# A change to a kernel

A Trainium2 kernel in raw Bass for eight cores. Each change is traced through the code before it is run; then its result is given, and at the end why.

## The inputs

From the reference program:

~~~python
kernel_name = 'mk_seq_preln_d1_jaxref_1024_80472a'
def setup_inputs(seed: int = 0):
    np.random.seed(seed)
    _w = jnp.asarray
    def _L0_attn_setup():
        import jax, jax.numpy as jnp
        import numpy as np
        B, S, D, H, DH, FF = (4, 4096, 1024, 16, 64, 4096)
        EPS = 1e-06
        def _layer_norm(x, g, b):
            m = jnp.mean(x, axis=-1, keepdims=True)
            v = jnp.mean(jnp.square(x - m), axis=-1, keepdims=True)
            return (x - m) * jax.lax.rsqrt(v + 1e-05) * g + b
        key = jax.random.key(seed)
        ks = jax.random.split(key, 8)
        s = 0.02
        return {'src': jax.random.normal(ks[0], (B, S, D), dtype=jnp.float32), 'Wq': jax.random.normal(ks[1], (D, H * DH), dtype=jnp.float32) * s, 'bq': jnp.zeros((H * DH,), jnp.float32), 'Wk': jax.random.normal(ks[2], (D, H * DH), dtype=jnp.float32) * s, 'bk': jnp.zeros((H * DH,), jnp.float32), 'Wv': jax.random.normal(ks[3], (D, H * DH), dtype=jnp.float32) * s, 'bv': jnp.zeros((H * DH,), jnp.float32), 'Wo': jax.random.normal(ks[4], (H * DH, D), dtype=jnp.float32) * s, 'bo': jnp.zeros((D,), jnp.float32), 'W1': jax.random.normal(ks[5], (D, FF), dtype=jnp.float32) * s, 'b1': jnp.zeros((FF,), jnp.float32), 'W2': jax.random.normal(ks[6], (FF, D), dtype=jnp.float32) * s, 'b2': jnp.zeros((D,), jnp.float32), 'g1': jnp.ones((D,), jnp.float32), 'be1': jnp.zeros((D,), jnp.float32), 'g2': jnp.ones((D,), jnp.float32), 'be2': jnp.zeros((D,), jnp.float32)}
    _L0_attn_in = _L0_attn_setup()
    def _L0_ffn_setup():
        import jax, jax.numpy as jnp
        import numpy as np
        R = 64
        key = jax.random.key(seed)
        k1, k2, k3 = jax.random.split(key, 3)
        B, S, D_IN, D_OUT = (8, 4096, 1024, 1024)
        x = jax.random.normal(k1, (B, S, D_IN), dtype=jnp.float32)
        weight = jax.random.normal(k2, (D_OUT, D_IN), dtype=jnp.float32) * (1.0 / np.sqrt(D_IN))
        disha = jax.random.normal(k3, (R, D_OUT), dtype=jnp.float32) * 0.01
        return {'x': x, 'weight': weight, 'disha': disha}
    _L0_ffn_in = _L0_ffn_setup()
    _d = {
        "L0_attn_src": _L0_attn_in["src"],
        "L0_attn_Wq": _L0_attn_in["Wq"],
        "L0_attn_bq": _L0_attn_in["bq"],
        "L0_attn_Wk": _L0_attn_in["Wk"],
        "L0_attn_bk": _L0_attn_in["bk"],
        "L0_attn_Wv": _L0_attn_in["Wv"],
        "L0_attn_bv": _L0_attn_in["bv"],
        "L0_attn_Wo": _L0_attn_in["Wo"],
        "L0_attn_bo": _L0_attn_in["bo"],
        "L0_attn_W1": _L0_attn_in["W1"],
        "L0_attn_b1": _L0_attn_in["b1"],
        "L0_attn_W2": _L0_attn_in["W2"],
        "L0_attn_b2": _L0_attn_in["b2"],
        "L0_attn_g1": _L0_attn_in["g1"],
        "L0_attn_be1": _L0_attn_in["be1"],
        "L0_attn_g2": _L0_attn_in["g2"],
        "L0_attn_be2": _L0_attn_in["be2"],
        "L0_ffn_weight": _L0_ffn_in["weight"],
        "L0_ffn_disha": _L0_ffn_in["disha"],
    }
    _x0 = _d["L0_attn_src"]
    _d["L0_attn_src"] = jax.random.normal(jax.random.fold_in(jax.random.key(seed), 1), (8, 4096, 1024), dtype=_x0.dtype)
    del _x0
    return _d
~~~

## The kernel

This version passes the check below. Parts that the changes do not touch are left out, as marked.

~~~python
import contextlib
import numpy as np
import ml_dtypes
import concourse.bass as bass
import concourse.mybir as mybir
from concourse.bass_utils import run_bass_kernel_spmd
F32 = mybir.dt.float32
BF16 = mybir.dt.bfloat16
U8 = mybir.dt.uint8
AF = mybir.ActivationFunctionType
ALU = mybir.AluOpType
S, D, P, T, H, DH, FF = 4096, 1024, 128, 32, 16, 64, 4096
NCH = D // P
NFCH = FF // P
NSUP = T // 2
LAG = 5
HALF = 512
# ... lines 18 to 20 left out
def build_nc():
# ... lines 22 to 44 left out
    out_d = nc.dram_tensor("out", [S, D], F32, kind="ExternalOutput").ap()
# ... lines 46 to 49 left out
    with es:
# ... lines 51 to 54 left out
        def VB(off, n):
            return av[:, off:off + 2 * n].bitcast(BF16)
        def chunks(v):
            return v.rearrange("p (c s) -> p c s", c=NCH)
        w2_v = [VB(2048 * c, D) for c in range(NFCH)]
        REG = [65536 + 16384 * r for r in range(6)]
        w1_v = [chunks(VB(REG[j], NCH * D)) for j in range(4)]
        m_v = chunks(VB(REG[4], NCH * D))
        wf_v = chunks(VB(REG[5], NCH * D))
        wk_v = chunks(VB(REG[1], NCH * D))
        wv_v = chunks(VB(REG[4], NCH * D))
        wq_v = chunks(VB(REG[5], NCH * D))
        wo_v = chunks(VB(REG[2], NCH * D))
        W = 163840
        srcT = [chunks(VB(REG[3], NCH * 512)), chunks(VB(REG[3] + 8192, NCH * 512))]
        xbuf = [VF(W, D), VF(W + 4096, D)]
        zf = VF(W + 8192, D)
        kacc = VF(W + 12288, D)
        xbst = VF(W + 16384, D)
        be2b = VF(W + 20480, D)
        kbf = [VB(W + 24576, D), VB(W + 26624, D)]
        vbf = [VB(W + 28672, D), VB(W + 30720, D)]
        srcbf = [VB(W + 32768, D), VB(W + 34816, D)]
        kahi, kalo = srcbf
        bq1b = VF(W + 36864, D)
        zfq = VF(W + 40960, D)
        bqs, shareb = VB(2048 * 29, D), VB(W + 50688, P)
        bqt = VF(2048 * 14, D)
        qn = [VB(2048 * 30, D), VB(2048 * 31, D)]
        bk1b = VF(W + 45056, D)
        ebf = VB(W + 51200, D)
        eqs, eqj = VB(W + 53248, D), VB(W + 32768, D)
        xe = [VF(2048 * (16 + 2 * k), D) for k in range(6)]
        kx = [VB(2048 * 28, D), VB(2048 * 29, D)]
        zf1, ebf1 = VF(2048 * 14, D), VB(2048 * 30, D)
        slot = [VF(W + 4096 * k, D) for k in range(6)]
        g1b, be1b = VF(W + 24576, D), VF(W + 28672, D)
        bob = VB(W + 57344, D)
        nb = VB(W + 34816, D)
        g2b = VF(W + 36864, D)
        dsh2 = g2b
        x1T = [chunks(VB(W + 45056, NCH * 256)), chunks(VB(W + 40960, NCH * 256))]
        hT = [VB(W + 49152 + 512 * k, 256) for k in range(3)]
        qf = [VB(W + 51200, D), VB(W + 53248, D)]
# ... lines 99 to 104 stand in the diff
        kvz = VB(W + 55296, D)
        hL = [VB(b + 512 * k, 256) for b in (W + 45056, W + 51200, W + 57344) for k in range(8)]
        nbL = [nb, b2b]
        nTL = [chunks(VB(W + 28672, D)), chunks(VB(W + 24576, D))]
        o = W + 61440
        identb = VB(o, P)
        onesb = VB(o + 256, P)
        b1c = VF(o + 512, NFCH)
        mrc = VF(o + 640, 2 * T).rearrange("p (k t) -> p k t", k=2)
        m0c, r0c = VF(o + 640, T), VF(o + 768, T)
        nm0c = VF(o + 896, T)
        nmu = [VF(o + 1024 + 4 * k, 1) for k in range(2)]
        nma = [VF(o + 1032 + 4 * k, 1) for k in range(2)]
        bvc = VF(o + 1088, NCH)
        zh = [VF(o + 1536 + 64 * k, H) for k in range(2)]
        bnst = [VF(o + 1152 + 48 * k, 12).rearrange("p (k n) -> p k n", k=2) for k in range(6)]
        mvu = [VF(o + 1440 + 8 * k, 2) for k in range(2)]
        mvt = [VF(o + 1456 + 8 * k, 2) for k in range(2)]
        mvx = [VF(o + 1472 + 8 * k, 2) for k in range(2)]
        ru = [VF(o + 1488 + 4 * k, 1) for k in range(2)]
        rt = [VF(o + 1496 + 4 * k, 1) for k in range(2)]
        rx = [VF(o + 1504 + 4 * k, 1) for k in range(2)]
        ec, km1, mhc = [VF(o + 1512 + 4 * k, 1) for k in range(3)]
        nc.const_aps.register(F32, EPS_LN, ec[:, 0:1])
        nc.const_aps.register(F32, -1.0, km1[:, 0:1])
        psY = es.enter_context(nc.psum_tensor("psY", [P, 2048], F32))
        psH = es.enter_context(nc.psum_tensor("psH", [P, 1024], F32))
        psS = es.enter_context(nc.psum_tensor("psS", [P, 1024], F32))
        psK, psV = psY[:, 0:1024], psY[:, 1024:2048]
        ybank = [psY[:, 512 * k:512 * (k + 1)] for k in range(4)]
        hbank = [psH[:, 0:256], psH[:, 512:768]]
        sbank = [psS[:, 0:512], psS[:, 512:1024]]
        sbf = [psS.ap().bitcast(BF16)[:, 1024 * k:1024 * (k + 1)] for k in range(2)]
        hbf = [psH.ap().bitcast(BF16)[:, 1024 * k:1024 * (k + 1)] for k in range(2)]
        psT = sbf[1]
        def sema(name):
            return es.enter_context(nc.semaphore(name))
# ... lines 142 to 155 left out
        s_out = [sema("out0"), sema("out1")]
        s_tr = [sema("srcT0"), sema("srcT1")]
        s_tx, s_tn = [sema("x1T0"), sema("x1T1")], [sema("nT0"), sema("nT1")]
# ... lines 159 to 171 left out
        b_src, b_bo, b_at, b_t, b_bnt, b_mvt, b_rt = (sema("b_src"), sema("b_bo"), sema("b_at"),
                                                      sema("b_t"), sema("b_bnt"), sema("b_mvt"),
# ... lines 174 to 179 left out
        b_u, b_bnu, b_mvu, b_ru, b_gu, b_xa = (sema("b_u"), sema("b_bnu"), sema("b_mvu"),
                                               sema("b_ru"), sema("b_gu"), sema("b_xa"))
        b_bnx, b_mvx, b_rx, b_n, b_tn, b_nT, b_wf, b_o = (
            sema("b_bnx"), sema("b_mvx"), sema("b_rx"), sema("b_n"), sema("b_tn"), sema("b_nT"),
            sema("b_wf"), sema("b_o"))
        e_cen, e_tn, e_nT, s_oe = sema("e_cen"), sema("e_tn"), sema("e_nT"), sema("oe_out")
        b_ws, b_et, b_eu, b_ex = sema("b_ws"), sema("b_et"), sema("b_eu"), sema("b_ex")
        def home(j, sub):
            return slot[2 * (j % 3) + sub]
        def side(j):
            if j == NSUP - 1:
                return slot[2 * ((j + 1) % 3) + 1]
            return slot[2 * ((j + 2) % 3) + 1]
        def q_raw(j, sub):
            if j < 2:
                return slot[5].bitcast(BF16)[:, sub * D:(sub + 1) * D]
            return qf[1] if sub == 0 else home(j, 1).bitcast(BF16)[:, 0:D]
        def k_bank(t):
            return [psK, psV, psH.ap(), psK][t] if t < 4 else psK
        def v_bank(t):
            return [psV, psH.ap(), psK, psV][t] if t < 4 else psV
# ... lines 201 to 223 left out
        def sync_a(sy):
# ... lines 225 to 238 left out
            def src_turn(t):
                g, lo = t // 4, (t % 4) * P
# ... lines 241 to 243 left out
                sy.dma_start_transpose(srcT[g % 2][:, :, lo:lo + P], srcbf[t % 2][:, :]
# ... lines 245 to 277 left out
        def pool_a(gp):
            def k_sum(t):
# ... lines 280 to 282 left out
                else:
                    gp.wait_ge(a_ks, t)
                    gp.tensor_tensor(kacc[:, :], kacc[:, :], k_buf(t)[:, :],
                                     ALU.add).then_inc(a_ks, 1)
# ... lines 287 to 331 left out
        def act_a(sc):
# ... lines 333 to 350 left out
            def evac(t):
                g, lo = t // 4, (t % 4) * P
                sc.wait_ge(a_tr, t + 1)
                sc.activation(srcT[g % 2][:, :, lo:lo + P], chunks(psT), AF.Copy).then_inc(a_ev, 1)
# ... lines 355 to 364 left out
            sc.activation(rx[0][:, :], ec[:, :], AF.Exp)
# ... lines 366 to 399 left out
        def q_in(v, t):
# ... lines 401 to 405 left out
            v.tensor_tensor(zfq[:, :], psS[:, :], bq1b[:, :], ALU.add).then_inc(a_qz, 1)
# ... lines 407 to 434 left out
        def last_prep(v):
            v.memset(kvz[:, :], 0.0).then_inc(f_mem, 1)
            v.wait_ge(a_rstd, T)
            v.scalar_tensor_tensor(nm0c[:, :], m0c[:, :], -1.0, r0c[:, :], ALU.mult,
                                   ALU.mult).then_inc(f_nm, 1)
# ... lines 440 to 445 left out
        def dve_a(v):
            def stats(t):
# ... lines 448 to 455 left out
                if t >= 8:
# ... lines 457 to 459 left out
                    v.tensor_scalar(nmu[p][:, :], m0c[:, t:t + 1], -1.0, None,
                                    ALU.mult).then_inc(a_nmu, 1)
            def norm(t):
# ... lines 463 to 465 left out
                v.tensor_scalar(srcbf[t % 2][:, :], x_buf(t)[:, :], m0c[:, t:t + 1],
                                r0c[:, t:t + 1], ALU.subtract, ALU.mult).then_inc(a_src, 1)
            def x_be2(t):
# ... lines 469 to 474 left out
                v.tensor_tensor(xbst[:, :] if t >= 8 else x_buf(t)[:, :], x_buf(t)[:, :],
                                be2b[:, :], ALU.add).then_inc(a_xb, 1)
            def k_in(t):
# ... lines 478 to 484 left out
                v.tensor_tensor(z_buf(t)[:, :], k_bank(t), bk1b[:, :], ALU.add).then_inc(a_z, 1)
# ... lines 486 to 502 left out
            v.tensor_scalar(bk1b[:, :], bk1b[:, :], 1.0, None, ALU.add).then_inc(a_mem, 1)
# ... lines 504 to 526 left out
            v.tensor_scalar(bq1b[:, :], bq1b[:, :], 1.0, None, ALU.add).then_inc(a_bq, 1)
# ... lines 528 to 544 left out
        def q_half(te, t, nh):
            g, lo = t // 4, (t % 4) * P
# ... lines 547 to 560 left out
            bank = q_bank(t)[:, nh * HALF:(nh + 1) * HALF]
            for w in range(NCH):
                ii = te.matmul(bank, srcT[g % 2][:, w, lo:lo + P],
                               wq_v[:, w, nh * HALF:(nh + 1) * HALF], start=(w == 0),
                               stop=(w == NCH - 1 and not late))
            if late:
                ii = te.matmul(bank, shareb[:, :], bqs[:, nh * HALF:(nh + 1) * HALF], start=False,
# ... lines 568 to 573 left out
        def kv_sum(te, t):
            te.wait_ge(a_kb, t + 1)
            te.wait_ge(a_vb, t + 1)
            for c in range(NCH):
                ii = te.matmul(psH[:, c * P:(c + 1) * P], vbf[t % 2][:, c * P:(c + 1) * P],
# ... lines 579 to 581 left out
        def pe_a(te):
# ... lines 583 to 592 left out
            def proj(t, ps, wgt, done):
                lo = (t % 4) * P
                for w in range(NCH):
                    for nh in range(2):
                        ii = te.matmul(ps[:, nh * 512:(nh + 1) * 512],
                                       srcT[(t // 4) % 2][:, w, lo:lo + P],
# ... lines 599 to 601 left out
            def part(t, w, ps, wgt, done):
# ... lines 603 to 611 left out
            for w in range(NCH):
# ... lines 613 to 615 left out
                part(0, w, k_bank(0), wk_v, a_k)
                if w == 1:
                    te.wait_ge(a_ev, 2)
                    part(1, 0, k_bank(1), wk_v, a_k)
                if w >= 1:
                    part(1, w, k_bank(1), wk_v, a_k)
                if w == 3:
                    src_tr(2)
                if w == 5:
                    te.wait_ge(a_ev, 3)
                    for u in range(5):
                        part(2, u, k_bank(2), wk_v, a_k)
                if w >= 5:
                    part(2, w, k_bank(2), wk_v, a_k)
# ... lines 630 to 635 left out
            for w in range(NCH):
                te.wait_ge(s_wv[w], 16)
                part(0, w, v_bank(0), wv_v, a_v)
                part(1, w, v_bank(1), wv_v, a_v)
# ... lines 640 to 665 left out
        def x_in(sy, j, sub):
            sy.dma_start(home(j, sub)[:, :], x_d[(2 * j + sub) * P:(2 * j + sub + 1) * P, :]
                         ).then_inc(s_xs[sub], 16)
        def src_norm(sc, j, sub):
            t = 2 * j + sub
            sc.wait_ge(s_xs[sub], 16 * (j + 1))
            sc.activation(home(j, sub)[:, :], home(j, sub)[:, :], AF.Identity,
                          bias=nm0c[:, t:t + 1], scale=r0c[:, t:t + 1]).then_inc(b_src, 1)
        def bo_add(gp, j, sub):
            gp.wait_ge(b_src, 2 * j + sub + 1)
            gp.tensor_tensor(home(j, sub)[:, :], home(j, sub)[:, :], bob[:, :],
                             ALU.add).then_inc(b_bo, 1)
        def attn(te, j, sub, nh, bank):
            for c in range(NCH):
# ... lines 680 to 683 left out
                ii = te.matmul(bank, qT[sub][:, c, :],
                               m_v[:, c, nh * HALF:(nh + 1) * HALF], start=(c == 0),
                               stop=(c == NCH - 1))
            ii.then_inc(b_at, 1)
        def t_add(v, j, sub, nh, bank):
            half = home(j, sub)[:, nh * HALF:(nh + 1) * HALF]
            v.wait_ge(b_at, 4 * j + 2 * sub + nh + 1)
            v.wait_ge(b_bo, 2 * j + sub + 1)
            v.tensor_tensor(half, bank, half, ALU.add).then_inc(b_t, 1)
        def t_stats(v, j, sub):
            n = 2 * j + sub + 1
            v.wait_ge(b_t, 2 * n)
            v.bn_stats(bnst[sub][:, 0, :], home(j, sub)[:, 0:512])
            v.bn_stats(bnst[sub][:, 1, :], home(j, sub)[:, 512:1024]).then_inc(b_bnt, 1)
            v.wait_ge(b_bnt, n)
            v.bn_aggr(mvt[sub][:, :], bnst[sub][:, :, :]).then_inc(b_mvt, 1)
        def t_rstd(gp, j, sub):
            gp.wait_ge(b_mvt, 2 * j + sub + 1)
            gp.tensor_scalar(rt[sub][:, :], mvt[sub][:, 1:2], EPS_LN, None,
                             ALU.add).then_inc(b_et, 1)
            gp.wait_ge(b_et, 2 * j + sub + 1)
            gp.tensor_tensor(rt[sub][:, :], rt[sub][:, :], mhc[:, :], ALU.pow).then_inc(b_rt, 1)
        def x1(v, j, sub):
            n, hm = 2 * j + sub + 1, home(j, sub)
            v.wait_ge(b_mvt, n)
            v.scalar_tensor_tensor(hm[:, :], hm[:, :], mvt[sub][:, 0:1], g1b[:, :], ALU.subtract,
                                   ALU.mult).then_inc(b_gt, 1)
            v.wait_ge(b_gt, n)
            v.wait_ge(b_rt, n)
            v.scalar_tensor_tensor(hm[:, :], hm[:, :], rt[sub][:, 0:1], be1b[:, :], ALU.mult,
                                   ALU.add).then_inc(b_x1, 1)
        def x1_cast(sc, j, sub):
            sc.wait_ge(b_x1, 2 * j + sub + 1)
            if j >= 2:
                if sub == 1:
                    sc.wait_ge(s_tx[0], 16 * (j - 1))
                else:
                    sc.wait_ge(s_tn[1], 16 * (j - 1))
            elif 2 * j + sub >= 1:
                sc.wait_ge(b_tx, 2 * j + sub)
            sc.activation(nb[:, :], home(j, sub)[:, :], AF.Copy).then_inc(b_x1b, 1)
        def b2_add(gp, j, sub):
            gp.wait_ge(b_x1b, 2 * j + sub + 1)
            gp.wait_ge(b_x1, 2 * j + sub + 1)
            gp.tensor_tensor(home(j, sub)[:, :], home(j, sub)[:, :], b2b[:, :],
                             ALU.add).then_inc(b_b2, 1)
        def x1_turn(sy, j, sub):
            sy.wait_ge(b_x1b, 2 * j + sub + 1)
            sy.wait_ge(b_h, NFCH * (j - 1))
            sy.dma_start_transpose(x1T[j % 2][:, :, sub * P:(sub + 1) * P], nb[:, :]
# ... lines 734 to 742 stand in the diff
                ii = te.transpose(bank[:, c * P:(c + 1) * P], nb[:, c * P:(c + 1) * P],
                                  identb[:, :])
            ii.then_inc(b_tx, 1)
        def x1_out(sc, j, sub, bank):
            sc.wait_ge(b_tx, 2 * j + sub + 1)
            if j == 1:
                sc.wait_ge(b_qh, 4)
            sc.activation(x1T[j % 2][:, :, sub * P:(sub + 1) * P], chunks(bank),
                          AF.Copy).then_inc(b_xT, 1)
        def q_load(sy, j, sub):
            sy.dma_start(q_raw(j, sub)[:, :], q_d[2 * j + sub]).then_inc(s_qn[sub], 16)
        def q_turn(sy, j, sub):
            sy.wait_ge(b_qh, 2 * j + sub + 1)
            if sub == 1:
                sy.wait_ge(s_qt[0], 16 * (j - 1))
            sy.dma_start_transpose(qT[sub][:, :, :], q_raw(j, sub)[:, :]).then_inc(s_qt[sub], 16)
        def q_tr(te, j, sub):
            te.wait_ge(b_qh, 2 * j + sub + 1)
            if sub == 0:
                te.wait_ge(a_qt, T - 4 if j == 0 else T - 1)
            for c in range(NCH):
                ii = te.transpose(sbf[sub][:, c * P:(c + 1) * P],
                                  q_raw(j, sub)[:, c * P:(c + 1) * P], identb[:, :])
            ii.then_inc(b_qtr, 1)
        def q_tr_out(sc, j, sub):
            sc.wait_ge(b_qtr, 2 * j + sub + 1)
            if j == 1:
                sc.wait_ge(b_at, 2 * sub + 2)
            sc.activation(qT[sub][:, :, :], chunks(sbf[sub]), AF.Copy).then_inc(b_qT, 1)
        def q_den(v, j, sub, k, n, prod):
            v.tensor_reduce(zh[sub][:, k:k + n], prod.rearrange("p (h d) -> p h d", d=DH),
                            mybir.AxisListType.X, ALU.add).then_inc(b_den, 1)
        def q_scale(v, j, sub, done):
            n, q = 2 * j + sub + 1, q_raw(j, sub)
            v.wait_ge(b_den, done)
            v.tensor_scalar(zh[sub][:, :], zh[sub][:, :], EPS_Z, None, ALU.add).then_inc(b_de, 1)
# ... lines 779 to 783 left out
            v.tensor_tensor(qh, qh, zb, ALU.mult).then_inc(b_qh, 1)
        def q_tile(v, j, sub):
            v.wait_ge(s_qn[sub], 16 * (j + 1))
            q = q_raw(j, sub)
            if j == 1:
# ... lines 789 to 792 left out
                v.tensor_tensor(pr1[:, :], q[:, :], ksr[:, :], ALU.mult).then_inc(b_pr, 1)
# ... lines 794 to 796 left out
            else:
                n = 4 * (j - 2) + 2 * sub
                top = home(j, 1)[:, HALF:D]
# ... lines 800 to 802 left out
                else:
                    v.wait_ge(s_out[1], 16 * (j - 2))
                if sub == 1:
                    v.wait_ge(b_den, 4 + n)
                for h in range(2):
# ... lines 808 to 811 left out
                    v.tensor_tensor(prod[h], q[:, h * HALF:(h + 1) * HALF],
                                    ksr[:, h * HALF:(h + 1) * HALF], ALU.mult).then_inc(b_pr, 1)
# ... lines 814 to 819 left out
        def u_add(v, j, k):
            half = home(j, k // 2)[:, (k % 2) * HALF:(k % 2 + 1) * HALF]
            v.wait_ge(b_yd, 4 * j + k + 1)
            v.wait_ge(b_b2, 2 * j + k // 2 + 1)
            v.tensor_tensor(half, ybank[k], half, ALU.add).then_inc(b_u, 1)
        def u_stats(v, j, sub):
            n = 2 * j + sub + 1
            v.wait_ge(b_u, 2 * n)
            v.bn_stats(bnst[2 + sub][:, 0, :], home(j, sub)[:, 0:512])
            v.bn_stats(bnst[2 + sub][:, 1, :], home(j, sub)[:, 512:1024]).then_inc(b_bnu, 1)
            v.wait_ge(b_bnu, n)
            v.bn_aggr(mvu[sub][:, :], bnst[2 + sub][:, :, :]).then_inc(b_mvu, 1)
        def u_rstd(gp, j, sub):
            gp.wait_ge(b_mvu, 2 * j + sub + 1)
            gp.tensor_scalar(ru[sub][:, :], mvu[sub][:, 1:2], EPS_LN, None,
                             ALU.add).then_inc(b_eu, 1)
            gp.wait_ge(b_eu, 2 * j + sub + 1)
            gp.tensor_tensor(ru[sub][:, :], ru[sub][:, :], mhc[:, :], ALU.pow).then_inc(b_ru, 1)
        def u_gain(v, j, sub):
            hm = home(j, sub)
# ... lines 840 to 842 left out
            v.scalar_tensor_tensor(hm[:, :], hm[:, :], mvu[sub][:, 0:1], g2b[:, :], ALU.subtract,
                                   ALU.mult).then_inc(b_gu, 1)
        def xa(v, j, sub):
            n, hm = 2 * j + sub + 1, home(j, sub)
            v.wait_ge(b_gu, n)
            v.wait_ge(b_ru, n)
            v.wait_ge(s_xb, 16 * n)
            v.scalar_tensor_tensor(hm[:, :], hm[:, :], ru[sub][:, 0:1], side(j)[:, :], ALU.mult,
                                   ALU.add).then_inc(b_xa, 1)
            v.wait_ge(b_xa, n)
            v.bn_stats(bnst[4 + sub][:, 0, :], hm[:, 0:512])
            v.bn_stats(bnst[4 + sub][:, 1, :], hm[:, 512:1024]).then_inc(b_bnx, 1)
            v.wait_ge(b_bnx, n)
            v.bn_aggr(mvx[sub][:, :], bnst[4 + sub][:, :, :]).then_inc(b_mvx, 1)
        def x_rstd(gp, j, sub):
            gp.wait_ge(b_mvx, 2 * j + sub + 1)
            gp.tensor_scalar(rx[sub][:, :], mvx[sub][:, 1:2], EPS_LN, None,
                             ALU.add).then_inc(b_ex, 1)
            gp.wait_ge(b_ex, 2 * j + sub + 1)
            gp.tensor_tensor(rx[sub][:, :], rx[sub][:, :], mhc[:, :], ALU.pow).then_inc(b_rx, 1)
        def n_norm(v, j, sub):
            n = 2 * j + sub + 1
            v.wait_ge(b_rx, n)
            if sub == 1:
                v.wait_ge(s_tn[0], 16 * (j + 1))
            elif j == 0:
                v.wait_ge(b_tx, 4)
            else:
                v.wait_ge(s_tx[1], 16 * j)
            v.tensor_scalar(nb[:, :], home(j, sub)[:, :], mvx[sub][:, 0:1], rx[sub][:, 0:1],
# ... lines 873 to 880 stand in the diff
            half = home(j, sub)[:, nh * HALF:(nh + 1) * HALF]
            v.wait_ge(b_wf, 4 * j + 2 * sub + nh + 1)
            v.tensor_tensor(half, bank, half, ALU.add).then_inc(b_o, 1)
        def o_store(sy, j, sub):
            t = 2 * j + sub
            sy.wait_ge(b_o, 2 * t + 2)
            sy.dma_start(out_d[t * P:(t + 1) * P, :], home(j, sub)[:, :]).then_inc(s_out[sub], 16)
        mpair = [psH.ap(), psK]
        zring = [slot[4][:, 0:HALF], slot[4][:, HALF:D], nTf]
        M_DVE = [5, 7]
        M_ACT = [c for c in range(NCH) if c not in M_DVE]
        def m_done(eng, c):
            if c in M_ACT:
                eng.wait_ge(f_me, M_ACT.index(c) + 1)
            else:
                eng.wait_ge(f_md, M_DVE.index(c) + 1)
        def wf_in(sy, h):
            c, lo = h // 2, HALF * (h % 2)
            sy.dma_start(zring[h % 3], wf_d[c * P:(c + 1) * P, lo:lo + HALF]
                         ).then_inc(s_wf[h % 3], 16)
        def sync_f(sy):
            sy.wait_ge(a_src, T)
            sy.wait_ge(a_xb, T)
            x_in(sy, 0, 0)
            x_in(sy, 0, 1)
            for sub in range(2):
# ... lines 907 to 932 left out
        def pool_f(gp):
# ... lines 934 to 944 left out
            for sub in range(2):
                gp.wait_ge(s_qn[sub], 16)
                gp.tensor_tensor((pr0, pr0b)[sub][:, :], q_raw(0, sub)[:, :], ksr[:, :],
                                 ALU.mult).then_inc(f_pr, 1)
# ... lines 949 to 982 left out
        def dve_f(v):
# ... lines 984 to 986 left out
            kvp, kzp, ztmp, ksp = chunks(psH), chunks(kvz), chunks(zf), chunks(psK)
# ... lines 988 to 990 left out
            for r in range(2):
# ... lines 992 to 994 left out
                v.tensor_tensor(ztmp[x:y, :, x:y], ksp[x:y, :, x:y], bb, ALU.mult).then_inc(f_kv, 1)
            v.wait_ge(f_mem, 1)
            v.wait_ge(a_kv, T)
            for r in range(2):
                x, y = r * DH, (r + 1) * DH
                v.wait_ge(f_kv, r + 1)
                v.tensor_tensor(kzp[x:y, :, x:y], kvp[x:y, :, x:y], ztmp[x:y, :, x:y],
                                ALU.add).then_inc(f_kvz, 1)
# ... lines 1003 to 1013 left out
            t_add(v, 0, 0, 0, psH[:, 0:HALF])
            t_add(v, 0, 0, 1, psH[:, HALF:D])
            t_stats(v, 0, 0)
            t_add(v, 0, 1, 0, ybank[0])
            t_add(v, 0, 1, 1, ybank[1])
# ... lines 1019 to 1021 left out
            hm, n = home(0, 1), 2
            v.wait_ge(b_mvt, n)
            v.scalar_tensor_tensor(hm[:, :], hm[:, :], mvt[1][:, 0:1], g1b[:, :], ALU.subtract,
                                   ALU.mult).then_inc(b_gt, 1)
# ... lines 1026 to 1028 left out
            v.scalar_tensor_tensor(nb[:, :], hm[:, :], rt[1][:, 0:1], be1b[:, :], ALU.mult,
                                   ALU.add).then_inc(b_x1b, 1)
            q_out(v, T - 2)
            v.scalar_tensor_tensor(hm[:, :], hm[:, :], rt[1][:, 0:1], be1b[:, :], ALU.mult,
                                   ALU.add).then_inc(b_x1, 1)
        def pe_f(te):
            def m_proj(c):
# ... lines 1036 to 1042 left out
                for nh in range(2):
                    ii = te.matmul(mpair[c % 2][:, nh * HALF:(nh + 1) * HALF],
                                   kvz[:, c * P:(c + 1) * P],
                                   wo_v[:, c, nh * HALF:(nh + 1) * HALF], start=True, stop=True)
                ii.then_inc(f_m, 1)
            def attn_00(nh):
# ... lines 1049 to 1052 left out
                for c in range(NCH):
                    ii = te.matmul(psH[:, nh * HALF:(nh + 1) * HALF], qT[0][:, c, :],
                                   m_v[:, c, nh * HALF:(nh + 1) * HALF],
# ... lines 1056 to 1062 left out
            for part in sums:
                if part is kbf[1]:
                    te.wait_ge(a_kb, T)
                for nh in range(2):
                    ii = te.matmul(psK[:, nh * 512:(nh + 1) * 512], onesb[:, :],
                                   part[:, nh * 512:(nh + 1) * 512], start=(part is kahi),
                                   stop=(part is kbf[1]))
# ... lines 1070 to 1086 left out
            attn(te, 0, 1, 0, ybank[0])
            attn(te, 0, 1, 1, ybank[1])
# ... lines 1089 to 1095 left out
        def sync_b(sy, i):
            if i == 0:
                for h in range(3, 16):
                    sy.wait_ge(b_ws, h - 2)
                    wf_in(sy, h)
                    if h == 4:
                        q_store(sy, T - 2)
                    elif h == 5:
                        q_store(sy, T - 1)
                    elif h == 10:
                        sy.wait_ge(b_at, 8)
                        q_load(sy, 2, 0)
                        q_load(sy, 2, 1)
                    elif h in (13, 14):
                        q_turn(sy, 2, h - 13)
                sy.wait_ge(b_ws, 16)
                x_in(sy, 2, 0)
                sy.dma_start(g2b[:, :], g2_d).then_inc(s_g2, 16)
            else:
                sy.wait_ge(b_xa, 2 * i - 1)
                xb_in(sy, i - 1, 1)
                n_turn(sy, i - 1, 0)
                if i + 1 < NSUP:
                    sy.wait_ge(b_xa, 2 * i)
                    x_in(sy, i + 1, 1)
                n_turn(sy, i - 1, 1)
                if i + 2 < NSUP:
                    sy.wait_ge(b_at, 4 * (i + 2))
# ... lines 1124 to 1132 stand in the diff
                if i + 1 < NSUP:
                    x1_turn(sy, i + 1, 1)
            if i + 2 < NSUP:
                if i >= 1:
                    sy.wait_ge(s_out[0], 16 * i)
                    x_in(sy, i + 2, 0)
                    q_turn(sy, i + 2, 0)
                    q_turn(sy, i + 2, 1)
                sy.wait_ge(s_qt[1], 16 * (i + 1))
            elif i + 1 < NSUP:
                sy.wait_ge(s_out[1], 16 * i)
            else:
                sy.wait_ge(s_out[1], 16 * (i - 1))
            xb_in(sy, i, 0)
        def pool_b(gp, i):
            def w_sum(h):
                c, lo = h // 2, HALF * (h % 2)
                gp.wait_ge(s_wf[h % 3], 16 * (h // 3 + 1))
                if h == 0:
                    gp.wait_ge(s_dsh, 16)
                gp.tensor_tensor(wf_v[:, c, lo:lo + HALF], zring[h % 3], dsh2[:, lo:lo + HALF],
                                 ALU.add).then_inc(b_ws, 1)
            if i == 0:
                bo_add(gp, 1, 0)
                gp.wait_ge(a_q, T)
                for h in range(16):
                    w_sum(h)
# ... lines 1160 to 1188 left out
            else:
# ... lines 1190 to 1192 left out
                if i + 1 < NSUP:
                    t_rstd(gp, i + 1, 0)
                x_rstd(gp, i - 1, 1)
                if i + 1 < NSUP:
# ... lines 1197 to 1200 left out
            if i >= 1 and i + 2 < NSUP:
                bo_add(gp, i + 2, 0)
        LAST = NSUP - 1
        EARLY = NFCH - len(hL)
        def h_buf(n):
            c = n - NFCH * LAST
# ... lines 1207 to 1209 left out
        def act_b(sc, i):
            pre, post, far = i + 1 < NSUP, i >= 1, i + 2 < NSUP
            for c in range(NFCH):
# ... lines 1213 to 1216 left out
                if n >= 3 and n < NFCH * LAST + EARLY:
# ... lines 1218 to 1223 left out
                if c == 13 and pre and post:
                    src_norm(sc, i + 1, 1)
                if c == 3 and not post:
                    src_norm(sc, 1, 1)
                if c in (9, 10) and not post:
                    q_tr_out(sc, 1, c - 9)
                if c == (16 if post else 18) and pre:
                    x1_cast(sc, i + 1, 0)
                if c == 20 and not post:
                    x1_out(sc, 1, 0, sbf[0])
                if c == (21 if post else 22) and pre:
                    x1_cast(sc, i + 1, 1)
                if c == 25 and not post:
                    x1_out(sc, 1, 1, sbf[1])
                if c == 28 and post and far:
# ... lines 1239 to 1241 left out
        def dve_b(v, i):
            pre, post, far = i + 1 < NSUP, i >= 1, i + 2 < NSUP
            if post:
                for k in range(4):
                    u_add(v, i - 1, k)
            else:
                q_out(v, T - 1)
                q_tile(v, 1, 0)
                q_tile(v, 1, 1)
            if pre and i != 1:
                t_add(v, i + 1, 0, 0, sbank[0])
                t_add(v, i + 1, 0, 1, sbank[1])
            if post:
                u_stats(v, i - 1, 0)
                u_stats(v, i - 1, 1)
                u_gain(v, i - 1, 0)
                xa(v, i - 1, 0)
                u_gain(v, i - 1, 1)
            if i == 1:
                t_add(v, 2, 0, 0, sbank[0])
                t_add(v, 2, 0, 1, sbank[1])
            if pre:
                t_stats(v, i + 1, 0)
            if post:
                n_norm(v, i - 1, 0)
            if pre:
                x1(v, i + 1, 0)
            if post:
# ... lines 1270 to 1275 stand in the diff
                t_add(v, i + 1, 1, 1, sbank[1])
                t_stats(v, i + 1, 1)
                x1(v, i + 1, 1)
            if post and pre:
                o_add(v, i - 1, 1, 0, sbank[0])
                o_add(v, i - 1, 1, 1, sbank[1])
            if far:
                q_tile(v, i + 2, 0)
                q_tile(v, i + 2, 1)
        def y_step(te, n):
            i, c = n // NFCH, n % NFCH
            te.wait_ge(b_g, n + 1)
            if n == 0:
                te.wait_ge(s_w2, 16 * (NFCH - 3))
                te.wait_ge(a_qt, T)
            if n == NFCH - 3:
                te.wait_ge(s_w2b, 48)
            for k in range(2 if n >= NFCH * LAST + EARLY else 4):
                if c == 0 and i >= 1:
                    te.wait_ge(b_u, 4 * (i - 1) + k + 1)
                ii = te.matmul(ybank[k], h_buf(n)[:, (k // 2) * P:(k // 2 + 1) * P],
                               w2_v[c][:, (k % 2) * HALF:(k % 2 + 1) * HALF], start=(c == 0),
                               stop=(c == NFCH - 1))
                if c == NFCH - 1:
                    ii.then_inc(b_yd, 1)
            if c < NFCH - 1:
                ii.then_inc(b_y, 1)
        def pe_b(te, i):
            pre, post, far = i + 1 < NSUP, i >= 1, i + 2 < NSUP
            for c in range(NFCH):
# ... lines 1306 to 1312 left out
                    te.wait_ge(s_w1[c // NCH], 16 * NCH)
                if n >= 2:
                    te.wait_ge(b_g, n - 1)
                for w in range(NCH):
                    ii = te.matmul(hbank[n % 2], w1_v[c // NCH][:, w, (c % NCH) * P:(c % NCH + 1) * P],
                                   x1T[i % 2][:, w, :], start=(w == 0), stop=(w == NCH - 1))
                ii.then_inc(b_h, 1)
                if n >= 1:
                    y_step(te, n - 1)
                if c in (8, 9) and not post:
                    q_tr(te, 1, c - 8)
                if c == (0 if post else 13) and pre:
                    if i >= 2:
                        te.wait_ge(b_o, 4 * (i - 2) + 3)
                    attn(te, i + 1, 0, 0, sbank[0])
                if c == (1 if post else 14) and pre:
                    if i >= 2:
                        te.wait_ge(b_o, 4 * (i - 2) + 4)
                    elif i == 0:
                        te.wait_ge(b_qT, 4)
                    attn(te, i + 1, 0, 1, sbank[1])
                if c == 12 and post:
                    if pre:
                        te.wait_ge(b_t, 4 * (i + 1) + 1)
                    else:
                        te.wait_ge(b_o, 4 * (i - 2) + 3)
# ... lines 1339 to 1349 stand in the diff
                        te.wait_ge(b_o, 4 * (i - 1) + 1)
                    else:
                        te.wait_ge(b_t, 4 * (i + 1) + 1)
                    attn(te, i + 1, 1, 0, sbank[0])
                if c == (15 if post else 16) and pre:
                    if post:
                        te.wait_ge(b_o, 4 * (i - 1) + 2)
                    else:
                        te.wait_ge(b_t, 4 * (i + 1) + 2)
                    attn(te, i + 1, 1, 1, sbank[1])
                if c == 16 and post and pre:
                    te.wait_ge(b_t, 4 * (i + 1) + 3)
                    final(te, i - 1, 1, 0, sbank[0])
                if c == 17 and post and pre:
                    te.wait_ge(b_t, 4 * (i + 1) + 4)
                    final(te, i - 1, 1, 1, sbank[1])
                if c == 19 and not post:
                    te.wait_ge(b_t, 4 * (i + 1) + 3)
                    x1_tr(te, 1, 0, sbf[0])
# ... lines 1369 to 1378 stand in the diff
            sy.wait_ge(b_o, 4 * LAST + 2)
            sy.dma_start(out_d[(T - 3) * P:(T - 2) * P, :], home(LAST - 1, 1)[:, :]
                         ).then_inc(s_out[1], 16)
# ... lines 1382 to 1390 stand in the diff
        def act_e(sc):
            def rstd(sub):
                n = 2 * LAST + sub + 1
                sc.wait_ge(b_mvu, n)
                sc.activation(ru[sub][:, :], mvu[sub][:, 1:2], AF.Ln, bias=EPS_LN).then_inc(b_eu, 1)
                sc.wait_ge(b_eu, n)
                sc.activation(ru[sub][:, :], ru[sub][:, :], AF.Exp, scale=-0.5).then_inc(b_ru, 1)
            sc.wait_ge(b_x1, 2 * LAST + 1)
            sc.activation(rt[0][:, :], ec[:, :], AF.Exp)
            rstd(0)
            for sub in range(2):
                if sub == 1:
                    rstd(1)
                for nh in range(2):
                    sc.wait_ge(e_tn, 2 * sub + nh + 1)
                    sc.activation(nTL[sub][:, 4 * nh:4 * nh + 4, :],
# ... lines 1407 to 1413 stand in the diff
                n, hm = 2 * LAST + sub + 1, home(LAST, sub)
                for nh in range(2):
                    u_add(v, LAST, 2 * sub + nh)
                    v.wait_ge(b_u, 4 * LAST + 2 * sub + nh + 1)
                    ii = v.bn_stats(bnst[2 + sub][:, nh, :], hm[:, nh * HALF:(nh + 1) * HALF])
                ii.then_inc(b_bnu, 1)
                v.wait_ge(b_bnu, n)
                v.bn_aggr(mvu[sub][:, :], bnst[2 + sub][:, :, :]).then_inc(b_mvu, 1)
            def centre(sub):
                v.wait_ge(b_mvx, 2 * LAST + sub + 1)
                if sub == 0:
                    v.wait_ge(s_tn[1], 16 * LAST)
                for nh in range(2):
# ... lines 1427 to 1451 stand in the diff
                    te.wait_ge(e_cen, 2 * sub + nh + 1)
# ... lines 1453 to 1474 stand in the diff
                    ii = te.matmul(ybank[k], hL[c - EARLY][:, P:2 * P],
                                   w2_v[c][:, (k % 2) * HALF:(k % 2 + 1) * HALF], start=False,
# ... lines 1477 to 1489 stand in the diff
                sync_a(sy)
                sync_f(sy)
                for i in range(NSUP):
                    sync_b(sy, i)
                sync_e(sy)
            @blk.gpsimd
            def _(gp):
                pool_a(gp)
                pool_f(gp)
                for i in range(NSUP):
                    pool_b(gp, i)
                pool_e(gp)
            @blk.scalar
            def _(sc):
                act_a(sc)
                act_f(sc)
                for i in range(NSUP):
                    act_b(sc, i)
                act_e(sc)
            @blk.vector
            def _(v):
                dve_a(v)
                dve_f(v)
                for i in range(NSUP):
                    dve_b(v, i)
                dve_e(v)
            @blk.tensor
            def _(te):
                pe_a(te)
                pe_f(te)
                for i in range(NSUP):
# ... lines 1521 to 1554 left out
~~~

## The check

Each version is built for the chip and then run in the instruction-level simulator with its race detector on. The run must end, and the outputs must be finite and agree with the reference within bounds. A version can fail by a data race, a semaphore race, a deadlock, NaN or inf, wrong values, a read of memory that it has not written, or a refusal by the build. The simulator fills memory that was never written with NaN and refuses most reads of bytes that still belong to an earlier tile. The race detector takes semaphore waits and drains, with what follows from them, as order. Queue order serves between TensorE's matmuls and transposes, except in the row-tile case below; on another engine it does not order a compute instruction's write after an earlier compute instruction's read, whatever the distance. It also counts as data races, when nothing orders them, two engines on one PSUM bank and 32-partition quadrant, reads included; two matmuls from different row tiles of one tiling mode into one bank and quadrant; and two Pool instructions in which different Q7 cores both read or both write the same 16 partitions, the cores being counted from each operand's start partition. A wait on an engine's compute instruction covers its earlier compute instructions. Most reads of SBUF or PSUM bytes last written under another tensor's name are refused, padding included.

## Change 1, to the kernel above

~~~diff
--- before.py
+++ after.py
@@ -99,6 +99,7 @@
         qT = [chunks(v) for v in qf]
         nT = chunks(VB(W + 55296, D))
         nTf = VF(W + 55296, HALF)
+        nTh = chunks(VB(W + 26624, D))
         pr0, pr0b, pr1 = VF(W + 16384, D), VF(W + 45056, D), VF(W + 40960, D)
         b2b = VB(W + 32768, D)
         ksr = VB(W + 59392, D)
@@ -734,9 +735,12 @@
                                    ).then_inc(s_tx[sub], 16)
         def n_turn(sy, j, sub):
             sy.wait_ge(b_n, 2 * j + sub + 1)
-            if 4 * j + 2 * sub > 0:
-                sy.wait_ge(b_wf, 4 * j + 2 * sub)
-            sy.dma_start_transpose(nT[:, :, :], nb[:, :]).then_inc(s_tn[sub], 16)
+            if j == LAST - 1 and sub == 1:
+                sy.dma_start_transpose(nTh[:, :, :], nb[:, :]).then_inc(s_tn[sub], 16)
+            else:
+                if 4 * j + 2 * sub > 0:
+                    sy.wait_ge(b_wf, 4 * j + 2 * sub)
+                sy.dma_start_transpose(nT[:, :, :], nb[:, :]).then_inc(s_tn[sub], 16)
         def x1_tr(te, j, sub, bank):
             te.wait_ge(b_x1b, 2 * j + sub + 1)
             for c in range(NCH):
@@ -873,8 +877,9 @@
                             ALU.subtract, ALU.mult).then_inc(b_n, 1)
         def final(te, j, sub, nh, bank):
             te.wait_ge(s_tn[sub], 16 * (j + 1))
+            turned = nTh if j == LAST - 1 and sub == 1 else nT
             for c in range(NCH):
-                ii = te.matmul(bank, nT[:, c, :], wf_v[:, c, nh * HALF:(nh + 1) * HALF],
+                ii = te.matmul(bank, turned[:, c, :], wf_v[:, c, nh * HALF:(nh + 1) * HALF],
                                start=(c == 0), stop=(c == NCH - 1))
             ii.then_inc(b_wf, 1)
         def o_add(v, j, sub, nh, bank):
@@ -1124,9 +1129,13 @@
                     q_load(sy, i + 2, 0)
                 if i + 1 < NSUP:
                     x1_turn(sy, i + 1, 0)
-                o_store(sy, i - 1, 0)
                 if i + 1 < NSUP:
+                    o_store(sy, i - 1, 0)
                     o_store(sy, i - 1, 1)
+                else:
+                    sy.wait_ge(b_o, 4 * LAST - 3)
+                    sy.dma_start(out_d[(T - 4) * P:(T - 3) * P, 0:HALF],
+                                 home(LAST - 1, 0)[:, 0:HALF]).then_inc(s_out[0], 16)
                 if i + 2 < NSUP:
                     sy.wait_ge(s_out[1], 16 * i)
                     q_load(sy, i + 2, 1)
@@ -1270,6 +1279,7 @@
                 xa(v, i - 1, 1)
                 n_norm(v, i - 1, 1)
                 o_add(v, i - 1, 0, 0, sbank[0])
+            if post and pre:
                 o_add(v, i - 1, 0, 1, sbank[1])
             if pre:
                 t_add(v, i + 1, 1, 0, sbank[0])
@@ -1339,11 +1349,8 @@
                     if i == 1:
                         te.wait_ge(b_ws, 16)
                     final(te, i - 1, 0, 0, sbank[0])
-                if c == 13 and post:
-                    if pre:
-                        te.wait_ge(b_t, 4 * (i + 1) + 2)
-                    else:
-                        te.wait_ge(b_o, 4 * (i - 2) + 4)
+                if c == 13 and post and pre:
+                    te.wait_ge(b_t, 4 * (i + 1) + 2)
                     final(te, i - 1, 0, 1, sbank[1])
                 if c == (14 if post else 15) and pre:
                     if post:
@@ -1369,10 +1376,15 @@
                 if c == 24 and not post:
                     te.wait_ge(b_t, 8)
                     x1_tr(te, 1, 1, sbf[1])
-        eF = [[psH[:, 0:512], psH[:, 512:1024]], [ybank[0], ybank[1]]]
+        PART = HALF + 256
+        eF0 = [psH[:, 0:512], psH[:, 512:1024]]
+        eF1 = [(0, HALF, ybank[0]), (HALF, PART, ybank[1][:, 0:256]), (PART, D, sbank[0][:, 0:256])]
         def sync_e(sy):
             sy.wait_ge(b_xa, 2 * LAST + 1)
             xb_in(sy, LAST, 1)
+            sy.wait_ge(b_o, 4 * LAST - 2)
+            sy.dma_start(out_d[(T - 4) * P:(T - 3) * P, HALF:D], home(LAST - 1, 0)[:, HALF:D]
+                         ).then_inc(s_out[0], 16)
             sy.wait_ge(b_o, 4 * LAST)
             sy.dma_start(out_d[(T - 2) * P:(T - 1) * P, :], home(LAST, 0)[:, :]
                          ).then_inc(s_out[0], 16)
@@ -1382,9 +1394,12 @@
             sy.wait_ge(b_o, 4 * LAST + 3)
             sy.dma_start(out_d[(T - 1) * P:T * P, 0:HALF], home(LAST, 1)[:, 0:HALF]
                          ).then_inc(s_out[1], 16)
-            sy.wait_ge(s_out[0], 16 * NSUP)
+            sy.wait_ge(b_o, 4 * LAST + 5)
+            sy.dma_start(out_d[(T - 1) * P:T * P, PART:D], home(LAST, 1)[:, PART:D]
+                         ).then_inc(s_oe, 16)
+            sy.wait_ge(s_out[0], 16 * (NSUP + 1))
             sy.wait_ge(s_out[1], 16 * NSUP)
-            sy.wait_ge(s_oe, 16)
+            sy.wait_ge(s_oe, 32)
         def pool_e(gp):
             for sub in range(2):
                 x_rstd(gp, LAST, sub)
@@ -1407,7 +1422,7 @@
                                   sbf[nh][:, 0:HALF].rearrange("p (c s) -> p c s", c=4),
                                   AF.Copy).then_inc(e_nT, 1)
             sc.wait_ge(b_o, 4 * LAST + 4)
-            sc.dma_start(out_d[(T - 1) * P:T * P, HALF:D], home(LAST, 1)[:, HALF:D]
+            sc.dma_start(out_d[(T - 1) * P:T * P, HALF:PART], home(LAST, 1)[:, HALF:PART]
                          ).then_inc(s_oe, 16)
         def dve_e(v):
             def sums(sub):
@@ -1427,25 +1442,26 @@
                     v.tensor_scalar(nbL[sub][:, nh * HALF:(nh + 1) * HALF],
                                     home(LAST, sub)[:, nh * HALF:(nh + 1) * HALF],
                                     mvx[sub][:, 0:1], None, ALU.subtract).then_inc(e_cen, 1)
-            def scaled(sub):
-                for nh in range(2):
-                    half = home(LAST, sub)[:, nh * HALF:(nh + 1) * HALF]
-                    v.wait_ge(b_wf, 4 * LAST - 2 + 4 * sub + nh + 1)
-                    if nh == 0:
-                        v.wait_ge(b_rx, 2 * LAST + sub + 1)
-                    v.scalar_tensor_tensor(half, eF[sub][nh], rx[sub][:, 0:1], half, ALU.mult,
-                                           ALU.add).then_inc(b_o, 1)
+            def scaled(lo, hi, bank, sub):
+                part = home(LAST, sub)[:, lo:hi]
+                v.scalar_tensor_tensor(part, bank, rx[sub][:, 0:1], part, ALU.mult,
+                                       ALU.add).then_inc(b_o, 1)
             for sub in range(2):
                 sums(sub)
                 u_gain(v, LAST, sub)
                 xa(v, LAST, sub)
                 centre(sub)
-            scaled(0)
+            o_add(v, LAST - 1, 0, 1, ybank[0])
+            v.wait_ge(b_rx, 2 * LAST + 1)
             for nh in range(2):
-                half = home(LAST - 1, 1)[:, nh * HALF:(nh + 1) * HALF]
-                v.wait_ge(b_wf, 4 * LAST + nh + 1)
-                v.tensor_tensor(half, ybank[2 + nh], half, ALU.add).then_inc(b_o, 1)
-            scaled(1)
+                v.wait_ge(b_wf, 4 * LAST - 2 + nh + 1)
+                scaled(nh * HALF, (nh + 1) * HALF, eF0[nh], 0)
+            o_add(v, LAST - 1, 1, 0, ybank[2])
+            o_add(v, LAST - 1, 1, 1, ybank[3])
+            v.wait_ge(b_rx, 2 * LAST + 2)
+            for k, (lo, hi, bank) in enumerate(eF1):
+                v.wait_ge(b_wf, 4 * LAST + 2 + k + 1)
+                scaled(lo, hi, bank, 1)
         def pe_e(te):
             def turn(sub):
                 for nh in range(2):
@@ -1453,22 +1469,28 @@
                     if sub == 1:
                         te.wait_ge(e_nT, nh + 1)
                     else:
-                        te.wait_ge(b_o, 4 * LAST - 2)
+                        te.wait_ge(b_o, 4 * LAST - 3)
                     for c in range(4):
                         ii = te.transpose(sbf[nh][:, c * P:(c + 1) * P],
                                           nbL[sub][:, nh * HALF + c * P:nh * HALF + (c + 1) * P],
                                           identb[:, :])
                     ii.then_inc(e_tn, 1)
-            def last(sub):
-                for nc4 in range(2):
-                    te.wait_ge(e_nT, 2 * sub + nc4 + 1)
-                    for nh in range(2):
-                        for c in range(4 * nc4, 4 * nc4 + 4):
-                            ii = te.matmul(eF[sub][nh], nTL[sub][:, c, :],
-                                           wf_v[:, c, nh * HALF:(nh + 1) * HALF],
-                                           start=(c == 0), stop=(c == NCH - 1))
-                        if nc4 == 1:
-                            ii.then_inc(b_wf, 1)
+            def last_0():
+                te.wait_ge(e_nT, 2)
+                for nh in range(2):
+                    for c in range(NCH):
+                        ii = te.matmul(eF0[nh], nTL[0][:, c, :],
+                                       wf_v[:, c, nh * HALF:(nh + 1) * HALF],
+                                       start=(c == 0), stop=(c == NCH - 1))
+                    ii.then_inc(b_wf, 1)
+            def last_1():
+                te.wait_ge(b_o, 4 * LAST - 2)
+                te.wait_ge(e_nT, 4)
+                for lo, hi, bank in eF1:
+                    for c in range(NCH):
+                        ii = te.matmul(bank, nTL[1][:, c, :], wf_v[:, c, lo:hi],
+                                       start=(c == 0), stop=(c == NCH - 1))
+                    ii.then_inc(b_wf, 1)
             y_step(te, NFCH * NSUP - 1)
             for k in (2, 3):
                 for c in range(EARLY, NFCH):
@@ -1477,13 +1499,15 @@
                                    stop=(c == NFCH - 1))
                 ii.then_inc(b_yd, 1)
             turn(0)
-            last(0)
+            te.wait_ge(b_u, 4 * LAST + 1)
+            final(te, LAST - 1, 0, 1, ybank[0])
+            last_0()
             te.wait_ge(b_u, 4 * LAST + 3)
             final(te, LAST - 1, 1, 0, ybank[2])
             turn(1)
             te.wait_ge(b_u, 4 * LAST + 4)
             final(te, LAST - 1, 1, 1, ybank[3])
-            last(1)
+            last_1()
         with nc.Block("main", no_gpsimd_drain=True) as blk:
             @blk.sync
             def _(sy):
~~~

### Trace

1. The diff in order.
 - `nTh`: new view of the arena, bytes W+26624 to W+28672.
 - `n_turn`: for (j=14, sub=1) the transpose goes to `nTh` without a `b_wf` wait.
 - `final`: for (14,1) reads `nTh`.
 - `sync_b(15)`: stores only the left half of `home(14,0)`, on `b_o` 57.
 - `dve_b(15)`: `o_add(14,0,1)` dropped there.
 - `pe_b(15)`: `final(14,0,1)` at c == 13 dropped, with its `b_o` wait.
 - `eF` split into `eF0` (psH) and three-part `eF1` (ybank[0], 256 columns of ybank[1], 256 columns of sbank[0]).
 - `sync_e`, `act_e`: stores cut differently, closing counts changed (`s_out[0]` 17 increments, `s_oe` 32).
 - `dve_e`: `scaled` takes ranges; `o_add` is now used for (14,0,1), (14,1,0) and (14,1,1).
 - `pe_e`: `turn(0)` waits `b_o` 57; `final(14,0,1)` added on ybank[0]; `last` becomes `last_0` and `last_1`.

2. `nTh`. LAST = 15, so j = 14 is the special case. `g1b` covers W+24576 to W+28672, so `nTh` takes its upper half. Is `g1b` still being read? Its last use is `x1(v, 15, 1)` in `dve_b(14)`; `n_turn(14,1)` waits `b_n` 30, which is `n_norm(14,1)` in `dve_b(15)`, later on VectorE. That wait covers the earlier read. `nTL[1]` ends at W+26624 and `nTL[0]` begins at W+28672, so neither overlaps. Both views belong to `av`, so the name is the same. The offset 163840+26624 = 190464 is a multiple of 32, and the dtype is bf16: legal for the transpose.

3. `nT` now keeps (14,0) until pe_e's `final(14,0,1)`. Does anything overwrite it? `n_turn(14,1)` goes elsewhere, and the `hL` pieces at W+45056, W+51200 and W+57344, each 4096 bytes, leave W+55296 to W+57344 alone. `nb` is rewritten by `centre(0)` only after `s_tn[1]` reaches 240, the fifteenth transpose for sub 1, which is `n_turn(14,1)`. Closed.

4. Order of `b_wf` on TensorE. Before super 14 the count is 56.
 - `final(14,0,0)`: 57, in pe_b(15).
 - `final(14,0,1)`: 58.
 - `last_0`: 59 and 60.
 - `final(14,1,0)`: 61.
 - `final(14,1,1)`: 62.
 - `last_1`: 63, 64, 65.

5. Consumers on VectorE, in program order.
 - `o_add(14,0,0)` waits 4·14+0+0+1 = 57: matches.
 - `o_add(14,0,1, ybank[0])` waits 58: matches.
 - `eF0` loop: `4 * LAST - 2 + nh + 1` gives 59 and 60: matches.
 - `o_add(v, LAST - 1, 1, 0, ybank[2])`: its line `v.wait_ge(b_wf, 4 * j + 2 * sub + nh + 1)` gives 56+2+0+1 = 59. The producer reaches 61.
 - `o_add(v, LAST - 1, 1, 1, ybank[3])` gives 60. The producer reaches 62.
 - `eF1`: `4 * LAST + 2 + k + 1` gives 63, 64, 65: matches.
 The removed lines read `v.wait_ge(b_wf, 4 * LAST + nh + 1)`, that is 61 and 62, so the removal took the correct wait away.

6. Does anything else order `final(14,1,0)` before that read of ybank[2]? VectorE has just waited for 60, which `last_0` supplies. The only wait between is `b_rx` 31, before the `eF0` loop, on Pool's statistic for (15,0). `final(14,1,0)` comes after `last_0` on TensorE and is not covered by 59 or 60. The earlier use of ybank[2] is `u_add(15,2)`, already on VectorE; TensorE waits for it with `b_u` 63, which orders the old read before the new write, not the new write before the new read. No line closes it.

7. The extent of it: the eight matmuls of `final(14,1,0)` write ybank[2], 128 partitions by 512 columns, while `tensor_tensor(half, bank, half)` reads the same bank. The Trainium skill's PSUM page says a TensorE write and a VectorE read of one bank and quadrant must be kept apart by a semaphore; the hardware does not arbitrate. For ybank[3] the wait 60 is likewise short of 62. The numbers would also be the old Y accumulation or a partial one, but the unordered pair is itself a fault on every schedule.

8. Could the run stop before this? Deadlock: `turn(0)` needs `e_cen` 1 and 2 and `b_o` 57; `o_add(14,0,0)` needs `final(14,0,0)`, which precedes it in pe_b(15). `final(14,0,1)` needs `b_u` 61, and `u_add(15,0)` comes early in dve_e. `last_1` needs `b_o` 58, which `o_add(14,0,1)` gives after `b_wf` 58. `turn(1)` needs `centre(1)`, issued before any of the `o_add` calls in dve_e. No cycle.

9. Banks of the other new matmuls. `final(14,0,1)` on ybank[0] follows `b_u` 61, the read by `u_add(15,0)`. `last_1` on ybank[0] follows `b_o` 58. ybank[1] was read by `u_add(15,1)`, before `centre(1)`, which `e_nT` 4 covers through `turn(1)`. sbank[0] was emptied by ACT copies, which `e_nT` 4 also covers. `turn(0)` writes sbank[1] without a later wait than 57; its previous user is `final(13,1,1)`, read by `o_add` at `b_o` 56. All closed.

10. Stores. `b_o`: 57, 58, then 59 and 60 (`eF0`), 61 and 62, then 63, 64, 65. sync_e waits 58, 60, 62, 63 and 65; ACT waits 64. Each matches the nominal writer. `s_out[0]`: 14 whole stores, two halves and one more make 17, equal to NSUP + 1; `s_oe` gets two, 32. Closed.

11. Weighing. The counts for stores, new banks and `nTh` hold. The certain fault is the reuse of `o_add` for super 14's second tile: its formula assumes the finals arrive in tile order, but `last_0` increments `b_wf` twice before them. VectorE reads ybank[2], then ybank[3], with no order against TensorE's writes. The forecast is a data race in PSUM, met at ybank[2]; wrong values would be its consequence.

Verdict before the run: it fails with a data race (chance of passing: 3 in 100).

### Result

The version failed with a data race.

~~~text
PsumBankConflict: PSUM bank conflict (core 0): DVE READ(psY) and the earlier PE WRITE(psY) both use PSUM bank 2, partitions 0-31, and nothing orders them: the earlier instruction is PE instruction #9090 and engine DVE is only synchronized with PE instructions through #9082.
Prior Instruction I-17300 :  PE Matmult out=[dt.float32@psY_set+1024:[[2048, 128], [1, 512]]] in=[dt.bfloat16@arena_set+80896:[[113536, 128], [1, 512]], dt.bfloat16@arena_set+96128:[[113536, 128], [1, 128]]] start_tensor_calc=False stop_tensor_calc=True tile_size=(128, 128) tile_position=(0, 0)  update:S[b_wf]++1
Current Instruction I-6621 : DVE TensorTensor out=[dt.float32@arena_set+46080:[[56768, 128], [1, 512]]] in=[dt.float32@psY_set+1024:[[2048, 128], [1, 512]], dt.float32@arena_set+46080:[[56768, 128], [1, 512]]] op=AluOpType.add  update:S[b_o]++1
~~~

## Trying a fix

Step 5 found it. The current DVE TensorTensor on psY+1024 is o_add(14,1,0), released at b_wf 59. PE #9090 ends final(14,1,0), increment 61; #9082 ends last_0, increment 60. ybank[3] has the same slip, so waits for 61 and 62 are needed.

~~~diff
--- before.py
+++ after.py
@@ -1457,5 +1457,7 @@
                 v.wait_ge(b_wf, 4 * LAST - 2 + nh + 1)
                 scaled(nh * HALF, (nh + 1) * HALF, eF0[nh], 0)
+            v.wait_ge(b_wf, 4 * LAST + 1)
             o_add(v, LAST - 1, 1, 0, ybank[2])
+            v.wait_ge(b_wf, 4 * LAST + 2)
             o_add(v, LAST - 1, 1, 1, ybank[3])
             v.wait_ge(b_rx, 2 * LAST + 2)
~~~

Waits for 61 and 62 name the finals that fill ybank[2] and ybank[3]; the lower waits inside o_add become harmless. No semaphore count moves. Both finals need only b_u 63 and 64, s_tn[1] and turn(1), all supplied before these waits, so no cycle forms. last_1 needs b_o 58, given earlier. The remaining risk is a later fault in the three-part tail that the first one hid. Chance of passing: 92 in 100.

The patched version passed the check.

The run confirms the patch on the simulator, not on a chip; neither wait was tested alone. It cures the fault, adding no more order than the two reads need and giving up no part of the change. The forecast's "Both finals need only b_u 63 and 64, s_tn[1] and turn(1)" is false: `final(14,1,0)` stands before `turn(1)` and does not need it, and both finals also queue behind `turn(0)`, `final(14,0,1)` and `last_0`, whose waits include `b_o` 57, `b_u` 61 and `e_nT` 2. No cycle follows.

## Why change 1 failed

The deciding rule is in the Trainium skill's PSUM page: a TensorE write and a VectorE read of one bank and quadrant need a semaphore. The page measures a hardware error and wrong reads when they overlap, and an early read could take old or unfinished sums. Before the change, the explicit wait in `dve_e` protected these adds by following the issue order on TensorE, not the tile order that `o_add` assumes. A chip would be exposed too; not run.

The trace in hindsight. The forecast before the first run was right. Step 5 decided it by setting the waits against the increments, and step 6 showed that no other wait orders the pair.

The `ybank[3]` shortfall of step 7 is a second instance by arithmetic; no run reported it, and the patched version mends both at once. The doubts closed in steps 2, 3, 8, 9 and 10 (`nTh`, the kept `nT`, deadlock, the moved banks, the stores) lie in code that the repair leaves alone, and the patched version passed the check.

To carry over. When a tail stage interleaves matmul groups of different tiles on one counting semaphore, recount every reused helper's wait formula against the new issue order on TensorE, since a count already met by a group issued earlier on TensorE does not order the later group that writes this bank.
